# A change to a kernel

A Trainium2 kernel in raw Bass. Each change is traced through the code before it is run; then its result is given, and at the end why.

## The inputs

From the reference program:

~~~python
kernel_name = 'mk_perceiver_d1_seqx_r4_75c85e'
~~~

The reference program's inputs, by name, type and shape:

~~~text
x: float32 [2, 64, 256]
ctx_1024: float32 [2, 1024, 256]
L0_xattn_Wq: float32 [256, 256]
L0_xattn_Wk: float32 [256, 256]
L0_xattn_Wv: float32 [256, 256]
L0_xattn_gru_wih: float32 [768, 256]
L0_xattn_gru_whh: float32 [768, 256]
L0_xattn_gru_bih: float32 [768]
L0_xattn_gru_bhh: float32 [768]
L0_xattn_slot_norm_w: float32 [256]
L0_xattn_input_norm_w: float32 [256]
L0_ffn_Wg: float32 [256, 8]
L0_ffn_bg: float32 [8]
L0_ffn_W1: float32 [8, 256, 1024]
L0_ffn_b1: float32 [8, 1024]
L0_ffn_W2: float32 [8, 1024, 256]
L0_ffn_b2: float32 [8, 256]
L0_ffn_gamma: float32 [256]
L0_ffn_beta: float32 [256]
~~~

## The kernel

This version passes the check below.

~~~python
from contextlib import ExitStack
import concourse.bass as bass
from concourse import mybir
F32 = mybir.dt.float32
I32 = mybir.dt.int32
U32 = mybir.dt.uint32
ALU = mybir.AluOpType
ACT = mybir.ActivationFunctionType
AX_X = mybir.AxisListType.X
P = 128
RSQRT_SEED = float(0x5F3759DF - (1 << 22) - (1 << 31))
PI = 3.1415927410125732
class Steps:
    def __init__(self, sem):
        self.sem, self.base, self.local, self.turn, self.per_turn = sem, 0, 0, None, 0
    def after(self, instruction):
        instruction.then_inc(self.sem, 1)
        self.local += 1
        return self.local
    def count(self, local):
        if self.turn is None:
            return self.base + local
        return self.turn * self.per_turn + (self.base + local)
    def enter(self, turn, per_turn):
        self.base, self.local, self.turn, self.per_turn = self.base + self.local, 0, turn, per_turn
    def leave(self, turns):
        assert self.local == self.per_turn, (self.local, self.per_turn)
        self.base, self.local, self.turn = self.base + turns * self.per_turn, 0, None
def perceiver_layer(nc, x, ctx, attn_w, gru_w, expert_w, cols, rows, b2, out):
    B, M, D = ctx.shape
    T = x.shape[0]
    K = T // B
    C = D // P
    E = expert_w.shape[0]
    MT = M // P
    FC = (expert_w.shape[2] // (2 * C)) // P
    FF = FC * P
    G = 3 * C
    TURNS = 3
    HEADS = 16
    DK = D // HEADS
    RMS_EPS, SUM_EPS, LN_EPS, GATE_EPS = 1e-6, 1e-6, 1e-5, 1e-8
    SCALE = float(D) ** -0.5
    assert T == P and B == 2 and C == 2
    W_SLOT, W_IN = 0, C
    B_IH = 2 * C
    B_HH = B_IH + G
    B1 = B_HH + G
    WG = B1 + E * FC
    NCOLS = WG + C * E
    R_IN, R_BG, R_GAMMA, R_BETA = 0, D, D + E, 2 * D + E
    NROWS = 3 * D + E
    assert cols.shape[1] == NCOLS and rows.shape[1] == NROWS
    with ExitStack() as stack:
        def sb(name, shape, dt=F32):
            return stack.enter_context(nc.sbuf_tensor(name, shape, dt))
        def sem(name):
            return stack.enter_context(nc.semaphore(name))
        bank = [None] * 8
        scores_ps = stack.enter_context(nc.psum_tensor("scores_ps", [P, MT, B, T], F32))
        gates_ps = stack.enter_context(nc.psum_tensor("gates_ps", [P, 4 * C, T], F32))
        for i in range(4):
            bank[i] = scores_ps[:, i * MT // 4:(i + 1) * MT // 4, :, :].rearrange("p t b k -> p (t b k)")
        for i in range(2):
            bank[4 + i] = gates_ps[:, i * 2 * C:(i + 1) * 2 * C, :].rearrange("p g k -> p (g k)")
        for i in (6, 7):
            bank[i] = stack.enter_context(nc.psum_tensor(f"bank{i}", [P, 512], F32))[:, :]
        def inside(area):
            at = [0]
            def place(shape):
                n = 1
                for k in shape[1:]:
                    n *= k
                assert at[0] + n <= area.shape[1]
                view = area[:, at[0]:at[0] + n]
                at[0] += n
                if len(shape) == 3:
                    view = view.rearrange("p (a b) -> p a b", a=shape[1])
                return view
            return place
        w1w2 = sb("w1w2", [P, E, 2 * C * FF])
        ctx_n = sb("ctx_n", [P, B, MT, D + 1])
        ctx_t = sb("ctx_t", [P, C, B * M])
        aw = sb("aw", [P, 3, C, D])
        gw = sb("gw", [P, 2, C, G * P])
        w_qk = sb("w_qk", [P, C, D])
        w_vi = sb("w_vi", [P, C, G * P])
        colv = sb("colv", [P, NCOLS])
        rowv = sb("rowv", [P, NROWS])
        b2s = sb("b2s", [E, D])
        xs = sb("xs", [P, D])
        xn = sb("xn", [P, D])
        ident = sb("ident", [P, P])
        ones = sb("ones", [P, P])
        same_batch = sb("same_batch", [P, P])
        same_slot = sb("same_slot", [P, P])
        slots = sb("slots", [P, C, T])
        attn = sb("attn", [P, MT, B, K])
        mx = sb("mx", [P, MT, B])
        den = sb("den", [P, MT, B])
        loop_tile = inside(aw[:, :, :, :].rearrange("p w c d -> p (w c d)"))
        sq = loop_tile([P, C, T])
        q_t = loop_tile([P, C, T])
        rz = loop_tile([P, 2 * C, T])
        hh = loop_tile([P, C, T])
        hq = loop_tile([P, C, T])
        rh = sb("rh", [P, C, T])
        nn = sb("nn", [P, C, T])
        u_n = sb("u_n", [P, D])
        u_t = sb("u_t", [P, C, T])
        rs_v = sb("rs_v", [P, T])
        rs_y = sb("rs_y", [P, T])
        rs_a = sb("rs_a", [P, T])
        c_v = sb("c_v", [P, 1])
        c_inv = sb("c_inv", [P, 1])
        b_rz = sb("b_rz", [P, 2 * C])
        b_hn = sb("b_hn", [P, C])
        ms = sb("ms", [P, B, MT])
        ms_v = sb("ms_v", [P, MT])
        ms_y = sb("ms_y", [P, MT])
        ms_a = sb("ms_a", [P, MT])
        r_ctx = sb("r_ctx", [P, B, MT])
        st6 = sb("st6", [P, 6])
        mv = sb("mv", [P, 2])
        s_v = sb("s_v", [P, 1])
        s_y = sb("s_y", [P, 1])
        s_a = sb("s_a", [P, 1])
        rstd = sb("rstd", [P, 1])
        later = inside(ctx_t[:, :, :].rearrange("p c m -> p (c m)"))
        x1 = later([P, D])
        red = later([P, DK])
        m_t = sb("m_t", [DK, P])
        ang = later([P, P])
        mixw = later([P, P])
        row_sum = sb("row_sum", [P, 1])
        row_inv = sb("row_inv", [P, 1])
        x2 = later([P, D])
        xf_t = later([P, C, T])
        gl = later([P, E])
        g8 = later([P, 8])
        gneg = later([P, 1])
        gsum = later([P, 1])
        ginv = later([P, 1])
        gtop = later([P, 8])
        gix = sb("gix", [P, 8], U32)
        gixf = later([P, 8])
        iota = sb("iota", [P, E])
        pick = later([P, 2, E])
        cw = later([P, E])
        cw_t = sb("cw_t", [E, P])
        h_t = later([P, 4, T])
        acc = later([P, D])
        fin = later([P, D])
        x_in, cols_in, rows_in, b2_in = sem("x_in"), sem("cols_in"), sem("rows_in"), sem("b2_in")
        aw_in, wih_in, whh_in = sem("aw_in"), sem("wih_in"), sem("whh_in")
        ctx_in = [[sem(f"ctx_in{b}_{h}") for h in range(2)] for b in range(B)]
        expert_in = [sem(f"expert_in{e}") for e in range(E)]
        out_done = sem("out_done")
        pool_step, consts_ready = sem("pool_step"), sem("consts_ready")
        vec_step = sem("vec_step")
        ln_ready = sem("ln_ready")
        ctx_sq = sem("ctx_sq")
        r_ready = sem("r_ready")
        ctx_n_act, ctx_n_vec = sem("ctx_n_act"), sem("ctx_n_vec")
        pair_t = sem("pair_t")
        pair_act, pair_vec = sem("pair_act"), sem("pair_vec")
        x_t = sem("x_t")
        w_qk_done, w_vi_done = sem("w_qk_done"), sem("w_vi_done")
        w_qk_out = sem("w_qk_out")
        w_vi_vec, w_vi_act = sem("w_vi_vec"), sem("w_vi_act")
        slots_ready = sem("slots_ready")
        sq_ready = sem("sq_ready")
        ssq_ready = sem("ssq_ready")
        q_raw = sem("q_raw")
        gh_ready = sem("gh_ready")
        q_ready = sem("q_ready")
        scores_ready = sem("scores_ready")
        shifted = sem("shifted")
        exp_ready = sem("exp_ready")
        attn_ready = sem("attn_ready")
        u_raw = sem("u_raw")
        u_n_ready = sem("u_n_ready")
        u_turned = sem("u_turned")
        u_ready = sem("u_ready")
        gx_ready = sem("gx_ready")
        r_gate = sem("r_gate")
        z_gate = sem("z_gate")
        n_pre = sem("n_pre")
        n_ready = sem("n_ready")
        slots_back = sem("slots_back")
        red_ready, m_raw, m_ready, ang_raw = sem("red_ready"), sem("m_raw"), sem("m_ready"), sem("ang_raw")
        ang_ready, sin_ready, sin2_ready, mix_exp, mix_ready = (
            sem("ang_ready"), sem("sin_ready"), sem("sin2_ready"), sem("mix_exp"), sem("mix_ready"))
        mixed = sem("mixed")
        xf_ready = sem("xf_ready")
        gate_raw, gate_ready, gate_exp, cw_ready, cw_turned, cw_t_ready, bias2 = (
            sem("gate_raw"), sem("gate_ready"), sem("gate_exp"), sem("cw_ready"), sem("cw_turned"),
            sem("cw_t_ready"), sem("bias2"))
        hidden, gelu_done, down_done, y_ready, y_folded = (
            sem("hidden"), sem("gelu_done"), sem("down_done"), sem("y_ready"), sem("y_folded"))
        fin_ready = sem("fin_ready")
        r_ps = bank[6][:, 0:C * T].rearrange("p (c k) -> p c k", c=C)
        q_ps = bank[6][:, C * T:2 * C * T].rearrange("p (c k) -> p c k", c=C)
        z_ps = gates_ps[:, 0:C, :]
        hn_ps = gates_ps[:, 2 * C:3 * C, :]
        xn_ps = gates_ps[:, 3 * C:4 * C, :]
        u_ps = bank[7][:, 0:D + 1]
        ut_ps = bank[7][:, 0:C * T].rearrange("p (c k) -> p c k", c=C)
        ssq_ps = bank[7][:, 512 - T:512]
        GROUPS = 4
        GT = MT // GROUPS
        def group(tile, g):
            return tile[:, g * GT:(g + 1) * GT]
        def own_scores(g):
            v = group(scores_ps, g).rearrange("p t b (h k) -> p t (b h) k", h=B)
            return v[:, :, 0:B * B:B + 1, :]
        pair_banks = [4, 5, 7]
        PAIRS = B * MT // 2
        def context_tile(b, t):
            return ctx_n[:, b, t, 0:D].rearrange("p (c m) -> p c m", c=C)
        def squares_at(b, t):
            o = (b * MT + t) * P
            return ctx_t[:, :, o:o + P]
        def pair_act_count(j):
            return j // 2 + 1
        def pair_vec_count(j):
            return (j + 1) // 2
        block = stack.enter_context(nc.Block())
        @block.sync
        def _(sp):
            sp.dma_start(xs[:, :], x[:, :]).then_inc(x_in, 16)
            sp.dma_start(colv[:, :], cols[:, :]).then_inc(cols_in, 16)
            sp.dma_start(aw[:, :, :, :], attn_w[:, :, :, :]).then_inc(aw_in, 16)
            def load_context(b):
                src = ctx[b].rearrange("(p t) d -> p t d", t=MT)
                for h in range(2):
                    part = slice(h * MT // 2, (h + 1) * MT // 2)
                    sp.dma_start(ctx_n[:, b, part, 0:D], src[:, part, :]).then_inc(ctx_in[b][h], 16)
            load_context(0)
            sp.dma_start(gw[:, 0, :, :], gru_w[:, 0, :, :]).then_inc(wih_in, 16)
            load_context(1)
            sp.dma_start(gw[:, 1, :, :], gru_w[:, 1, :, :]).then_inc(whh_in, 16)
            sp.dma_start(rowv[:, :], rows.to_broadcast([P, NROWS])).then_inc(rows_in, 16)
            sp.dma_start(b2s[:, :], b2[:, :]).then_inc(b2_in, 16)
            for e in range(E):
                sp.dma_start(w1w2[:, e, :], expert_w[e]).then_inc(expert_in[e], 16)
            sp.wait_ge(fin_ready, 1)
            sp.dma_start(out[:, :], fin[:, :]).then_inc(out_done, 16)
            sp.wait_ge(out_done, 16)
        @block.gpsimd
        def _(pool):
            def diagonal(m, base):
                return pool.affine_select(out=m[:, :], in_=m[:, :], compare_op=ALU.not_equal, fill=1.0,
                                          base=base, pattern=[[-1, P]], channel_multiplier=1)
            pool.memset(ident[:, :], 0.0).then_inc(pool_step, 1)
            pool.wait_ge(pool_step, 1)
            diagonal(ident, 0).then_inc(consts_ready, 1)
            pool.memset(ones[:, :], 1.0).then_inc(consts_ready, 1)
            pool.memset(ctx_n[:, :, :, D:D + 1], 1.0).then_inc(consts_ready, 1)
            pool.memset(same_batch[:, :], 0.0).then_inc(pool_step, 1)
            pool.memset(same_slot[:, :], 0.0).then_inc(pool_step, 1)
            pool.wait_ge(pool_step, 3)
            for b in range(B):
                pool.memset(same_batch[b * K:(b + 1) * K, b * K:(b + 1) * K], 1.0).then_inc(consts_ready, 1)
            pool.wait_ge(consts_ready, 3 + B)
            for i, base in enumerate((0, K, -K)):
                diagonal(same_slot, base).then_inc(pool_step, 1)
                pool.wait_ge(pool_step, 4 + i)
            pool.iota(iota[:, :], pattern=[[1, E]], base=0, channel_multiplier=0,
                      allow_small_or_imprecise_dtypes=True).then_inc(consts_ready, 1)
        CONSTS = 3 + B + 1
        @block.scalar
        def _(act):
            for b in range(B):
                for t in range(1, MT, 2):
                    act.wait_ge(ctx_in[b][t * 2 // MT], 16)
                    last = act.activation(squares_at(b, t), context_tile(b, t), ACT.Square,
                                          accum_out=ms[:, b, t:t + 1])
                last.then_inc(ctx_sq, 1)
                act.wait_ge(r_ready, b + 1)
                for t in range(1, MT, 2):
                    act.activation(ctx_n[:, b, t, 0:D], ctx_n[:, b, t, 0:D], ACT.Copy,
                                   scale=r_ctx[:, b, t:t + 1]).then_inc(ctx_n_act, 1)
                for j in range(b * MT // 2, (b + 1) * MT // 2, 2):
                    act.wait_ge(pair_t, j + 1)
                    src = bank[pair_banks[j % 3]].rearrange("p (c m) -> p c m", c=C)
                    act.activation(ctx_t[:, :, j * 2 * P:(j + 1) * 2 * P], src, ACT.Copy).then_inc(pair_act, 1)
                if b == 0:
                    act.wait_ge(w_vi_done, 1)
                    act.wait_ge(cols_in, 16)
                    act.activation(w_vi[:, 0, :], scores_ps[:, 0:3, :, :].rearrange("p t b k -> p (t b k)"),
                                   ACT.Copy, scale=colv[:, W_IN:W_IN + 1]).then_inc(w_vi_act, 1)
            with act.Fori(0, TURNS) as turn:
                for c in range(C):
                    act.wait_ge(slots_ready, turn * C + (c + 1))
                    act.activation(sq[:, c, :], slots[:, c, :], ACT.Square).then_inc(sq_ready, 1)
                for g in range(GROUPS):
                    act.wait_ge(shifted, turn * GROUPS + (g + 1))
                    act.activation(group(attn, g), group(attn, g), ACT.Exp).then_inc(exp_ready, 1)
                act.wait_ge(gx_ready, turn * 3 + 1)
                for c in range(C):
                    last = act.activation(rz[:, c, :], r_ps[:, c, :], ACT.Tanh, scale=0.5, bias=b_rz[:, c:c + 1])
                last.then_inc(r_gate, 1)
                act.wait_ge(n_pre, turn + 1)
                act.activation(nn[:, :, :], nn[:, :, :], ACT.Tanh).then_inc(n_ready, 1)
                act.wait_ge(gx_ready, turn * 3 + 3)
                for c in range(C):
                    act.activation(rz[:, C + c, :], z_ps[:, c, :], ACT.Tanh, scale=0.5,
                                   bias=b_rz[:, C + c:C + c + 1]).then_inc(z_gate, 1)
            act.wait_ge(ang_ready, 1)
            act.activation(ang[:, :], ang[:, :], ACT.Sin, scale=0.5).then_inc(sin_ready, 1)
            act.wait_ge(sin2_ready, 1)
            act.activation(mixw[:, :], mixw[:, :], ACT.Exp).then_inc(mix_exp, 1)
            act.wait_ge(gate_ready, 1)
            act.activation(gl[:, :], gl[:, :], ACT.Exp, bias=gneg[:, 0:1], accum_out=gsum[:, 0:1])\
               .then_inc(gate_exp, 1)
            for n in range(E * FC):
                act.wait_ge(hidden, n + 1)
                if n >= 4:
                    act.wait_ge(down_done, n - 3)
                act.activation(h_t[:, n % 4, :], bank[n % 4][:, 0:T], ACT.Gelu,
                               bias=colv[:, B1 + n:B1 + n + 1]).then_inc(gelu_done, 1)
        @block.tensor
        def _(pe):
            pe.wait_ge(consts_ready, 3)
            pe.wait_ge(ln_ready, 1)
            for c in range(C):
                last = pe.transpose(q_ps[:, c, :], xn[:, c * P:(c + 1) * P], ident[:, :])
            last.then_inc(x_t, 1)
            pe.wait_ge(aw_in, 16)
            for i in range(C):
                for c in range(C):
                    last = pe.matmul(bank[3][:, i * D:(i + 1) * D], aw[:, 0, c, i * P:(i + 1) * P],
                                     aw[:, 1, c, :], start=(c == 0), stop=(c == C - 1))
            last.then_inc(w_qk_done, 1)
            def turn_pair(j):
                b, t = divmod(2 * j, MT)
                pe.wait_ge(ctx_n_vec, b * MT // 2 + t // 2 + 1)
                pe.wait_ge(ctx_n_act, b * MT // 2 + t // 2 + 1)
                if j >= 3:
                    if (j - 3) % 2:
                        pe.wait_ge(pair_vec, pair_vec_count(j - 3))
                    else:
                        pe.wait_ge(pair_act, pair_act_count(j - 3))
                for c in range(C):
                    for k in range(2):
                        o = (2 * c + k) * P
                        last = pe.transpose(bank[pair_banks[j % 3]][:, o:o + P],
                                            ctx_n[:, b, t + k, c * P:(c + 1) * P], ident[:, :])
                last.then_inc(pair_t, 1)
            pe.wait_ge(wih_in, 16)
            for i in range(C):
                for o, g0, g1 in ((0, 0, 2 * C), (2 * C, 2 * C, G)) if i == 0 else ((0, 0, C), (C, C, G)):
                    at = i * G + o
                    dst = bank[at * P // 512][:, at * P % 512:at * P % 512 + (g1 - g0) * P]
                    for c in range(C):
                        last = pe.matmul(dst, aw[:, 2, c, i * P:(i + 1) * P], gw[:, 0, c, g0 * P:g1 * P],
                                         start=(c == 0), stop=(c == C - 1))
                last.then_inc(w_vi_done, 1)
            for j in range(PAIRS):
                turn_pair(j)
            pe.wait_ge(w_qk_out, 1)
            pe.wait_ge(whh_in, 16)
            pe.wait_ge(pair_act, PAIRS // 2)
            pe.wait_ge(pair_vec, PAIRS // 2)
            with pe.Fori(0, TURNS) as turn:
                def hidden_gate(gate, dst):
                    for i in range(C):
                        g = gate * C + i
                        for c in range(C):
                            last = pe.matmul(dst[:, i, :], gw[:, 1, c, g * P:(g + 1) * P], slots[:, c, :],
                                             start=(i == 0 and c == 0), stop=False, skip_group_check=True)
                    return last
                pe.wait_ge(slots_ready, (turn + 1) * C)
                hidden_gate(0, r_ps)
                pe.wait_ge(sq_ready, (turn + 1) * C)
                for c in range(C):
                    last = pe.matmul(ssq_ps, ones[:, :], sq[:, c, :], start=(c == 0), stop=(c == C - 1))
                last.then_inc(ssq_ready, 1)
                for i in range(C):
                    for c in range(C):
                        last = pe.matmul(q_ps[:, i, :], w_qk[:, c, i * P:(i + 1) * P], slots[:, c, :],
                                         start=False, stop=(c == C - 1), skip_group_check=True)
                last.then_inc(q_raw, 1)
                hidden_gate(2, hn_ps).then_inc(gh_ready, 1)
                hidden_gate(1, z_ps)
                pe.wait_ge(w_vi_act, 1)
                pe.wait_ge(w_vi_vec, 1)
                pe.wait_ge(q_ready, turn + 1)
                for g in range(GROUPS):
                    for t in range(g * GT, (g + 1) * GT):
                        for b in range(B):
                            for c in range(C):
                                o = (b * MT + t) * P
                                last = pe.matmul(scores_ps[:, t, b, :], ctx_t[:, c, o:o + P], q_t[:, c, :],
                                                 start=(c == 0), stop=(c == C - 1))
                    last.then_inc(scores_ready, 1)
                for g in range(GROUPS):
                    pe.wait_ge(attn_ready, turn * GROUPS + (g + 1))
                    for t in range(g * GT, (g + 1) * GT):
                        for b in range(B):
                            last = pe.matmul(u_ps[b * K:(b + 1) * K, :], attn[:, t, b, :], ctx_n[:, b, t, :],
                                             start=(t == 0), stop=(t == MT - 1))
                last.then_inc(u_raw, 1)
                pe.wait_ge(u_n_ready, turn + 1)
                for c in range(C):
                    last = pe.transpose(ut_ps[:, c, :], u_n[:, c * P:(c + 1) * P], ident[:, :])
                last.then_inc(u_turned, 1)
                pe.wait_ge(u_ready, turn + 1)
                for gate, dst in ((0, r_ps), (2, xn_ps), (1, z_ps)):
                    for i in range(C):
                        g = gate * C + i
                        for c in range(C):
                            last = pe.matmul(dst[:, i, :], w_vi[:, c, g * P:(g + 1) * P], u_t[:, c, :],
                                             start=False, stop=(c == C - 1), skip_group_check=True)
                    last.then_inc(gx_ready, 1)
            pe.wait_ge(slots_ready, (TURNS + 1) * C)
            for c in range(C):
                last = pe.transpose(bank[6][:, c * P:(c + 1) * P], slots[:, c, :], ident[:, :])
            last.then_inc(slots_back, 1)
            pe.wait_ge(consts_ready, CONSTS)
            pe.wait_ge(red_ready, 1)
            pe.matmul(bank[7][0:DK, 0:P], red[:, :], same_slot[:, :], start=True, stop=True).then_inc(m_raw, 1)
            pe.wait_ge(m_ready, 1)
            pe.matmul(bank[7][:, P:2 * P], m_t[:, :], m_t[:, :], start=True, stop=True).then_inc(ang_raw, 1)
            pe.wait_ge(mix_ready, 1)
            pe.matmul(bank[6][:, 0:D], mixw[:, :], xn[:, :], start=True, stop=True).then_inc(mixed, 1)
            pe.wait_ge(ln_ready, 3)
            for c in range(C):
                last = pe.transpose(bank[7][:, c * T:(c + 1) * T], xn[:, c * P:(c + 1) * P], ident[:, :])
            last.then_inc(x_t, 1)
            pe.wait_ge(xf_ready, 1)
            for c in range(C):
                last = pe.matmul(bank[6][:, 0:E], xf_t[:, c, :], colv[:, WG + c * E:WG + (c + 1) * E],
                                 start=(c == 0), stop=(c == C - 1))
            last.then_inc(gate_raw, 1)
            def up(n):
                e, f = divmod(n, FC)
                if f == 0:
                    pe.wait_ge(expert_in[e], 16)
                if n >= 4:
                    pe.wait_ge(gelu_done, n - 3)
                for c in range(C):
                    last = pe.matmul(bank[n % 4][:, 0:T], w1w2[:, e, c * FF + f * P:c * FF + (f + 1) * P],
                                     xf_t[:, c, :], start=(c == 0), stop=(c == C - 1))
                last.then_inc(hidden, 1)
            def down(n):
                e, f = divmod(n, FC)
                pe.wait_ge(gelu_done, n + 1)
                if f == 0 and e >= 2:
                    pe.wait_ge(y_folded, e - 1)
                o = C * FF + f * D
                last = pe.matmul(bank[4 + e % 2][:, 0:D], h_t[:, n % 4, :], w1w2[:, e, o:o + D],
                                 start=(f == 0), stop=(f == FC - 1))
                last.then_inc(down_done, 1)
            LAG = 2
            for n in range(E * FC + LAG):
                if n < E * FC:
                    up(n)
                if n >= LAG:
                    down(n - LAG)
                if n == 6:
                    pe.wait_ge(cw_ready, 1)
                    pe.transpose(bank[7][0:E, 256:256 + P], cw[:, :], ident[:, :]).then_inc(cw_turned, 1)
                if n == 8:
                    pe.wait_ge(cw_t_ready, 1)
                    pe.wait_ge(b2_in, 16)
                    pe.matmul(bank[6][:, 256:256 + D], cw_t[:, :], b2s[:, :], start=True, stop=True)\
                      .then_inc(bias2, 1)
        @block.vector
        def _(dve):
            steps = Steps(vec_step)
            def step(instruction):
                dve.wait_ge(vec_step, steps.count(steps.after(instruction)))
            def rsqrt(mean, scale, eps, v, y, a, result):
                step(dve.tensor_scalar(v, mean, 0.5 * scale, 0.5 * eps, ALU.mult, ALU.add))
                step(dve.tensor_scalar(y.bitcast(I32), v.bitcast(I32), -0.5, RSQRT_SEED, ALU.mult, ALU.add))
                for n in range(3):
                    to = result if n == 2 else y
                    if v.shape[1] == 1:
                        step(dve.tensor_scalar(a, y, y, v, ALU.mult, ALU.mult))
                        step(dve.tensor_scalar(to, a, 1.5, y, ALU.subtract, ALU.mult))
                    else:
                        step(dve.tensor_tensor(a, y, y, ALU.mult))
                        step(dve.tensor_tensor(a, a, v, ALU.mult))
                        step(dve.scalar_tensor_tensor(out=to, in0=a, scalar=1.5, in1=y,
                                                      op0=ALU.subtract, op1=ALU.mult))
            def layernorm_stats(src):
                step(dve.bn_stats(st6[:, :], src))
                step(dve.bn_aggr(mv[:, :], st6[:, :]))
                rsqrt(mv[:, 1:2], 1.0, LN_EPS, s_v[:, :], s_y[:, :], s_a[:, :], rstd[:, :])
            def layernorm(dst, src):
                layernorm_stats(src)
                return dve.tensor_scalar(dst, src, mv[:, 0:1], rstd[:, 0:1], ALU.subtract, ALU.mult)
            dve.wait_ge(x_in, 16)
            layernorm(xn[:, :], xs[:, :]).then_inc(ln_ready, 1)
            dve.wait_ge(cols_in, 16)
            step(dve.tensor_tensor(b_rz[:, :], colv[:, B_IH:B_IH + 2 * C], colv[:, B_HH:B_HH + 2 * C], ALU.add))
            dve.tensor_scalar(b_rz[:, :], b_rz[:, :], 0.5, None, ALU.mult)
            dve.tensor_scalar(b_hn[:, :], colv[:, B_HH + 2 * C:B_HH + G], 0.5, None, ALU.mult)
            dve.wait_ge(x_t, 1)
            dve.tensor_copy(slots[:, :, :], q_ps).then_inc(slots_ready, C)
            def context_rms(b):
                for t in range(0, MT, 2):
                    dve.wait_ge(ctx_in[b][t * 2 // MT], 16)
                    last = dve.tensor_tensor_reduce(squares_at(b, t), context_tile(b, t), context_tile(b, t), 1.0, 0.0,
                                                    ALU.mult, ALU.add, ms[:, b, t:t + 1])
                step(last)
                dve.wait_ge(ctx_sq, b + 1)
                rsqrt(ms[:, b, :], 1.0 / D, RMS_EPS, ms_v[:, :], ms_y[:, :], ms_a[:, :], ms_a[:, :])
                dve.tensor_copy(r_ctx[:, b, :], ms_a[:, :]).then_inc(r_ready, 1)
                dve.wait_ge(r_ready, b + 1)
                for t in range(0, MT, 2):
                    dve.tensor_scalar(ctx_n[:, b, t, 0:D], ctx_n[:, b, t, 0:D], r_ctx[:, b, t:t + 1], None,
                                      ALU.mult).then_inc(ctx_n_vec, 1)
            def copy_pairs(b):
                for j in range(b * MT // 2 + 1, (b + 1) * MT // 2, 2):
                    dve.wait_ge(pair_t, j + 1)
                    src = bank[pair_banks[j % 3]].rearrange("p (c m) -> p c m", c=C)
                    dve.tensor_copy(ctx_t[:, :, j * 2 * P:(j + 1) * 2 * P], src).then_inc(pair_vec, 1)
            context_rms(0)
            context_rms(1)
            dve.wait_ge(w_vi_done, C)
            dve.tensor_scalar(w_vi[:, 1, :], scores_ps[:, 3:6, :, :].rearrange("p t b k -> p (t b k)"),
                              colv[:, W_IN + 1:W_IN + 2], None, ALU.mult).then_inc(w_vi_vec, 1)
            copy_pairs(0)
            copy_pairs(1)
            dve.wait_ge(w_qk_done, 1)
            dve.wait_ge(rows_in, 16)
            for i in range(C):
                last = dve.scalar_tensor_tensor(
                    out=w_qk[:, i, :], in0=bank[3][:, i * D:(i + 1) * D],
                    scalar=colv[:, W_SLOT + i:W_SLOT + i + 1], in1=rowv[:, R_IN:R_IN + D],
                    op0=ALU.mult, op1=ALU.mult)
            last.then_inc(w_qk_out, 1)
            def per_chunk(col):
                return col.unsqueeze(2).to_broadcast([P, C, T])
            def per_slot(tile):
                return tile.unsqueeze(3).to_broadcast([P, GT, B, K])
            def shift_scores(g, turn):
                mine = own_scores(g)
                dve.wait_ge(scores_ready, turn * GROUPS + (g + 1))
                step(dve.tensor_reduce(group(mx, g), mine, AX_X, ALU.max))
                dve.tensor_tensor(group(attn, g), mine, per_slot(group(mx, g)), ALU.subtract).then_inc(shifted, 1)
            def normalise(g, turn):
                dve.wait_ge(exp_ready, turn * GROUPS + (g + 1))
                step(dve.tensor_reduce(group(den, g), group(attn, g), AX_X, ALU.add))
                step(dve.reciprocal(group(den, g), group(den, g)))
                dve.tensor_tensor(group(attn, g), group(attn, g), per_slot(group(den, g)), ALU.mult)\
                   .then_inc(attn_ready, 1)
            with dve.Fori(0, TURNS) as turn:
                steps.enter(turn, STEPS_PER_TURN)
                dve.wait_ge(ssq_ready, turn + 1)
                rsqrt(ssq_ps, 1.0 / D, RMS_EPS, rs_v[:, :], rs_y[:, :], rs_a[:, :], rs_a[:, :])
                dve.wait_ge(q_raw, turn + 1)
                dve.scalar_tensor_tensor(out=q_t[:, :, :], in0=q_ps, scalar=SCALE,
                                         in1=rs_a[:, :].unsqueeze(1).to_broadcast([P, C, T]),
                                         op0=ALU.mult, op1=ALU.mult).then_inc(q_ready, 1)
                dve.wait_ge(gh_ready, turn + 1)
                step(dve.scalar_tensor_tensor(out=hh[:, :, :], in0=hn_ps, scalar=0.5,
                                              in1=per_chunk(b_hn[:, :]), op0=ALU.mult, op1=ALU.add))
                step(dve.tensor_tensor(hq[:, :, :], hh[:, :, :], per_chunk(colv[:, B_IH + 2 * C:B_IH + G]), ALU.add))
                for g in range(GROUPS):
                    shift_scores(g, turn)
                    if g >= 1:
                        normalise(g - 1, turn)
                normalise(GROUPS - 1, turn)
                dve.wait_ge(u_raw, turn + 1)
                step(dve.tensor_scalar(c_v[:, :], u_ps[:, D:D + 1], SUM_EPS, None, ALU.add))
                step(dve.reciprocal(c_inv[:, :], c_v[:, :]))
                dve.tensor_scalar(u_n[:, :], u_ps[:, 0:D], c_inv[:, 0:1], None, ALU.mult).then_inc(u_n_ready, 1)
                dve.wait_ge(u_turned, turn + 1)
                dve.tensor_copy(u_t[:, :, :], ut_ps).then_inc(u_ready, 1)
                dve.wait_ge(r_gate, turn + 1)
                step(dve.tensor_tensor(rh[:, :, :], rz[:, 0:C, :], hh[:, :, :], ALU.mult))
                dve.wait_ge(gx_ready, turn * 3 + 2)
                step(dve.tensor_tensor(nn[:, :, :], xn_ps, hq[:, :, :], ALU.add))
                dve.tensor_tensor(nn[:, :, :], nn[:, :, :], rh[:, :, :], ALU.add).then_inc(n_pre, 1)
                dve.wait_ge(n_ready, turn + 1)
                step(dve.tensor_tensor(hh[:, :, :], slots[:, :, :], nn[:, :, :], ALU.subtract))
                for c in range(C):
                    dve.wait_ge(z_gate, turn * C + (c + 1))
                    last = dve.scalar_tensor_tensor(out=hh[:, c, :], in0=rz[:, C + c, :], scalar=1.0,
                                                    in1=hh[:, c, :], op0=ALU.add, op1=ALU.mult)
                    steps.after(last)
                for c in range(C):
                    dve.wait_ge(vec_step, steps.count(steps.local - C + 1 + c))
                    dve.scalar_tensor_tensor(out=slots[:, c, :], in0=hh[:, c, :], scalar=0.5, in1=nn[:, c, :],
                                             op0=ALU.mult, op1=ALU.add).then_inc(slots_ready, 1)
            steps.leave(TURNS)
            dve.wait_ge(slots_back, 1)
            step(dve.tensor_tensor(x1[:, :], bank[6][:, 0:D], xs[:, :], ALU.add))
            step(layernorm(xn[:, :], x1[:, :]))
            dve.tensor_reduce(red[:, :], xn[:, :].rearrange("p (h k) -> p k h", h=HEADS), AX_X, ALU.add)\
               .then_inc(red_ready, 1)
            dve.wait_ge(m_raw, 1)
            dve.tensor_scalar(m_t[:, :], bank[7][0:DK, 0:P], 1.0 / (B * HEADS), None, ALU.mult).then_inc(m_ready, 1)
            dve.wait_ge(ang_raw, 1)
            dve.tensor_scalar(ang[:, :], bank[7][:, P:2 * P], PI, -PI, ALU.min, ALU.max).then_inc(ang_ready, 1)
            dve.wait_ge(sin_ready, 1)
            dve.tensor_tensor(mixw[:, :], ang[:, :], ang[:, :], ALU.mult).then_inc(sin2_ready, 1)
            dve.wait_ge(consts_ready, CONSTS)
            dve.wait_ge(mix_exp, 1)
            dve.tensor_tensor_reduce(mixw[:, :], mixw[:, :], same_batch[:, :], 1.0, 0.0, ALU.mult, ALU.add,
                                     row_sum[:, :]).then_inc(mix_ready, 1)
            dve.wait_ge(mix_ready, 1)
            step(dve.reciprocal(row_inv[:, :], row_sum[:, :]))
            dve.wait_ge(mixed, 1)
            step(dve.scalar_tensor_tensor(out=x2[:, :], in0=bank[6][:, 0:D], scalar=row_inv[:, 0:1],
                                          in1=x1[:, :], op0=ALU.mult, op1=ALU.add))
            layernorm(xn[:, :], x2[:, :]).then_inc(ln_ready, 2)
            dve.wait_ge(x_t, 2)
            dve.tensor_copy(xf_t[:, :, :], bank[7][:, 0:C * T].rearrange("p (c k) -> p c k", c=C))\
               .then_inc(xf_ready, 1)
            dve.wait_ge(gate_raw, 1)
            step(dve.tensor_tensor(gl[:, :], bank[6][:, 0:E], rowv[:, R_BG:R_BG + E], ALU.add))
            dve.tensor_reduce(gneg[:, :], gl[:, :], AX_X, ALU.max, negate=True).then_inc(gate_ready, 1)
            dve.wait_ge(gate_exp, 1)
            step(dve.reciprocal(ginv[:, :], gsum[:, :]))
            step(dve.tensor_scalar(gl[:, :], gl[:, :], ginv[:, 0:1], None, ALU.mult))
            step(dve.max(g8[:, :], gl[:, :]))
            step(dve.max_index(gix[:, :], g8[:, :], gl[:, :]))
            step(dve.tensor_copy(gixf[:, :], gix[:, :]))
            step(dve.tensor_scalar(gtop[:, 0:1], g8[:, 0:1], g8[:, 1:2], GATE_EPS, ALU.add, ALU.add))
            step(dve.reciprocal(gtop[:, 1:2], gtop[:, 0:1]))
            step(dve.tensor_scalar(gtop[:, 2:4], g8[:, 0:2], gtop[:, 1:2], None, ALU.mult))
            for i in range(2):
                step(dve.tensor_scalar(pick[:, i, :], iota[:, :], gixf[:, i:i + 1], gtop[:, 2 + i:3 + i],
                                       ALU.is_equal, ALU.mult))
            dve.tensor_tensor(cw[:, :], pick[:, 0, :], pick[:, 1, :], ALU.add).then_inc(cw_ready, 1)
            dve.wait_ge(cw_turned, 1)
            dve.tensor_copy(cw_t[:, :], bank[7][0:E, 256:256 + P]).then_inc(cw_t_ready, 1)
            dve.wait_ge(bias2, 1)
            dve.tensor_tensor(x2[:, :], x2[:, :], rowv[:, R_BETA:R_BETA + D], ALU.add)
            step(dve.tensor_copy(acc[:, :], bank[6][:, 256:256 + D]))
            dve.wait_ge(cw_ready, 1)
            for e in range(E):
                dve.wait_ge(down_done, FC * (e + 1))
                dve.scalar_tensor_tensor(out=acc[:, :], in0=bank[4 + e % 2][:, 0:D], scalar=cw[:, e:e + 1],
                                         in1=acc[:, :], op0=ALU.mult, op1=ALU.add).then_inc(y_folded, 1)
                dve.wait_ge(y_folded, e + 1)
            step(dve.bn_stats(st6[:, :], acc[:, :]))
            step(dve.bn_aggr(mv[:, :], st6[:, :]))
            dve.scalar_tensor_tensor(out=acc[:, :], in0=acc[:, :], scalar=mv[:, 0:1], in1=rowv[:, R_GAMMA:R_GAMMA + D],
                                     op0=ALU.subtract, op1=ALU.mult)
            rsqrt(mv[:, 1:2], 1.0, LN_EPS, s_v[:, :], s_y[:, :], s_a[:, :], rstd[:, :])
            dve.scalar_tensor_tensor(out=fin[:, :], in0=acc[:, :], scalar=rstd[:, 0:1], in1=x2[:, :],
                                     op0=ALU.mult, op1=ALU.add).then_inc(fin_ready, 1)
STEPS_PER_TURN = 32
def kernel(**inputs):
    import numpy as np
    import concourse.bacc as bacc
    from concourse.bass_utils import run_bass_kernel_spmd
    a = {k: np.asarray(v) for k, v in inputs.items()}
    B, K, D = a["x"].shape
    C = D // P
    E = a["L0_ffn_Wg"].shape[1]
    FF = a["L0_ffn_W1"].shape[2]
    def chunked(w):
        return w.reshape(-1, P, w.shape[-1]).transpose(1, 0, 2)
    def column(v):
        return v.reshape(-1, P).T
    x = a["x"].reshape(B * K, D)
    attn_w = np.stack([chunked(a[f"L0_xattn_W{n}"]) for n in "qkv"], axis=1)
    gru_w = np.stack([chunked(a[f"L0_xattn_gru_w{n}h"].T) for n in "ih"], axis=1)
    w1 = a["L0_ffn_W1"].reshape(E, C, P, FF).transpose(0, 2, 1, 3).reshape(E, P, C * FF)
    w2 = a["L0_ffn_W2"].reshape(E, FF // P, P, D).transpose(0, 2, 1, 3).reshape(E, P, C * FF)
    expert_w = np.concatenate([w1, w2], axis=2)
    cols = np.concatenate(
        [column(a["L0_xattn_slot_norm_w"]), column(a["L0_xattn_input_norm_w"]), column(a["L0_xattn_gru_bih"]),
         column(a["L0_xattn_gru_bhh"]), column(a["L0_ffn_b1"].reshape(-1)),
         chunked(a["L0_ffn_Wg"]).reshape(P, C * E)], axis=1)
    rows = np.concatenate([a["L0_xattn_input_norm_w"], a["L0_ffn_bg"], a["L0_ffn_gamma"], a["L0_ffn_beta"]])[None]
    arrays = {"in_x": x, "in_ctx": a["ctx_1024"], "in_attn_w": attn_w, "in_gru_w": gru_w,
              "in_expert_w": expert_w, "in_cols": cols, "in_rows": rows, "in_b2": a["L0_ffn_b2"]}
    arrays = {k: np.ascontiguousarray(v) for k, v in arrays.items()}
    nc = bacc.Bacc("TRN2", target_bir_lowering=False, num_devices=1)
    args = [nc.dram_tensor(n, v.shape, mybir.dt.from_np(v.dtype), kind="ExternalInput").ap()
            for n, v in arrays.items()]
    out = nc.dram_tensor("out", x.shape, F32, kind="ExternalOutput").ap()
    perceiver_layer(nc, *args, out)
    r = run_bass_kernel_spmd(nc, [arrays], core_ids=[0])
    return r.results[0]["out"].reshape(B, K, D)
~~~

## The check

Each version is built for the chip and then run in the instruction-level simulator with its race detector on. The run must end, and the outputs must be finite and agree with the reference within bounds. A version can fail by a data race, a semaphore race, a deadlock, NaN or inf, wrong values, a read of memory that it has not written, or a refusal by the build. The simulator fills memory that was never written with NaN and refuses most reads of bytes that still belong to an earlier tile. The race detector takes semaphore waits and drains, with what follows from them, as order. Queue order serves between TensorE's matmuls and transposes, except in the row-tile case below; on another engine it does not order a compute instruction's write after an earlier compute instruction's read, whatever the distance. It also counts as data races, when nothing orders them, two engines on one PSUM bank and 32-partition quadrant, reads included; two matmuls from different row tiles of one tiling mode into one bank and quadrant; and two Pool instructions in which different Q7 cores both read or both write the same 16 partitions, the cores being counted from each operand's start partition. A wait on an engine's compute instruction covers its earlier compute instructions. Most reads of SBUF or PSUM bytes last written under another tensor's name are refused, padding included.

## Change 1, to the kernel above

~~~diff
--- before.py
+++ after.py
@@ -271,25 +271,32 @@
         CONSTS = 3 + B + 1
         @block.scalar
         def _(act):
-            for b in range(B):
+            def context_squares(b):
                 for t in range(1, MT, 2):
                     act.wait_ge(ctx_in[b][t * 2 // MT], 16)
                     last = act.activation(squares_at(b, t), context_tile(b, t), ACT.Square,
                                           accum_out=ms[:, b, t:t + 1])
                 last.then_inc(ctx_sq, 1)
+            def context_scale(b):
                 act.wait_ge(r_ready, b + 1)
                 for t in range(1, MT, 2):
                     act.activation(ctx_n[:, b, t, 0:D], ctx_n[:, b, t, 0:D], ACT.Copy,
                                    scale=r_ctx[:, b, t:t + 1]).then_inc(ctx_n_act, 1)
+            def copy_pairs(b):
                 for j in range(b * MT // 2, (b + 1) * MT // 2, 2):
                     act.wait_ge(pair_t, j + 1)
                     src = bank[pair_banks[j % 3]].rearrange("p (c m) -> p c m", c=C)
                     act.activation(ctx_t[:, :, j * 2 * P:(j + 1) * 2 * P], src, ACT.Copy).then_inc(pair_act, 1)
-                if b == 0:
-                    act.wait_ge(w_vi_done, 1)
-                    act.wait_ge(cols_in, 16)
-                    act.activation(w_vi[:, 0, :], scores_ps[:, 0:3, :, :].rearrange("p t b k -> p (t b k)"),
-                                   ACT.Copy, scale=colv[:, W_IN:W_IN + 1]).then_inc(w_vi_act, 1)
+            context_squares(0)
+            context_scale(0)
+            context_squares(1)
+            copy_pairs(0)
+            context_scale(1)
+            copy_pairs(1)
+            act.wait_ge(w_vi_done, 1)
+            act.wait_ge(cols_in, 16)
+            act.activation(w_vi[:, 0, :], scores_ps[:, 0:3, :, :].rearrange("p t b k -> p (t b k)"),
+                           ACT.Copy, scale=colv[:, W_IN:W_IN + 1]).then_inc(w_vi_act, 1)
             with act.Fori(0, TURNS) as turn:
                 for c in range(C):
                     act.wait_ge(slots_ready, turn * C + (c + 1))
@@ -348,21 +355,22 @@
                         last = pe.transpose(bank[pair_banks[j % 3]][:, o:o + P],
                                             ctx_n[:, b, t + k, c * P:(c + 1) * P], ident[:, :])
                 last.then_inc(pair_t, 1)
-            pe.wait_ge(wih_in, 16)
-            for i in range(C):
-                for o, g0, g1 in ((0, 0, 2 * C), (2 * C, 2 * C, G)) if i == 0 else ((0, 0, C), (C, C, G)):
-                    at = i * G + o
-                    dst = bank[at * P // 512][:, at * P % 512:at * P % 512 + (g1 - g0) * P]
+            def combine(i):
+                for g0, g1 in ((0, 2 * C), (2 * C, G)) if i == 0 else ((0, C), (C, G)):
+                    at = (i * G + g0) * P
+                    dst = bank[at // 512][:, at % 512:at % 512 + (g1 - g0) * P]
                     for c in range(C):
                         last = pe.matmul(dst, aw[:, 2, c, i * P:(i + 1) * P], gw[:, 0, c, g0 * P:g1 * P],
                                          start=(c == 0), stop=(c == C - 1))
                 last.then_inc(w_vi_done, 1)
-            for j in range(PAIRS):
+            pe.wait_ge(wih_in, 16)
+            combine(0)
+            for j in range(PAIRS // 2):
                 turn_pair(j)
-            pe.wait_ge(w_qk_out, 1)
+            combine(1)
+            for j in range(PAIRS // 2, PAIRS):
+                turn_pair(j)
             pe.wait_ge(whh_in, 16)
-            pe.wait_ge(pair_act, PAIRS // 2)
-            pe.wait_ge(pair_vec, PAIRS // 2)
             with pe.Fori(0, TURNS) as turn:
                 def hidden_gate(gate, dst):
                     for i in range(C):
@@ -373,10 +381,13 @@
                     return last
                 pe.wait_ge(slots_ready, (turn + 1) * C)
                 hidden_gate(0, r_ps)
+                pe.wait_ge(pair_act, PAIRS // 2)
+                pe.wait_ge(pair_vec, PAIRS // 2)
                 pe.wait_ge(sq_ready, (turn + 1) * C)
                 for c in range(C):
                     last = pe.matmul(ssq_ps, ones[:, :], sq[:, c, :], start=(c == 0), stop=(c == C - 1))
                 last.then_inc(ssq_ready, 1)
+                pe.wait_ge(w_qk_out, 1)
                 for i in range(C):
                     for c in range(C):
                         last = pe.matmul(q_ps[:, i, :], w_qk[:, c, i * P:(i + 1) * P], slots[:, c, :],
@@ -472,19 +483,31 @@
             steps = Steps(vec_step)
             def step(instruction):
                 dve.wait_ge(vec_step, steps.count(steps.after(instruction)))
-            def rsqrt(mean, scale, eps, v, y, a, result):
-                step(dve.tensor_scalar(v, mean, 0.5 * scale, 0.5 * eps, ALU.mult, ALU.add))
-                step(dve.tensor_scalar(y.bitcast(I32), v.bitcast(I32), -0.5, RSQRT_SEED, ALU.mult, ALU.add))
+            def rsqrt(mean, scale, eps, v, y, a, result, signals=None, meanwhile=()):
+                meanwhile = list(meanwhile)
+                def newton_step(instruction):
+                    n = steps.after(instruction)
+                    if meanwhile:
+                        meanwhile.pop(0)()
+                    dve.wait_ge(vec_step, steps.count(n))
+                newton_step(dve.tensor_scalar(v, mean, 0.5 * scale, 0.5 * eps, ALU.mult, ALU.add))
+                newton_step(dve.tensor_scalar(y.bitcast(I32), v.bitcast(I32), -0.5, RSQRT_SEED, ALU.mult, ALU.add))
                 for n in range(3):
+                    if v.shape[1] == 1:
+                        newton_step(dve.tensor_scalar(a, y, y, v, ALU.mult, ALU.mult))
+                    else:
+                        newton_step(dve.tensor_tensor(a, y, y, ALU.mult))
+                        newton_step(dve.tensor_tensor(a, a, v, ALU.mult))
                     to = result if n == 2 else y
                     if v.shape[1] == 1:
-                        step(dve.tensor_scalar(a, y, y, v, ALU.mult, ALU.mult))
-                        step(dve.tensor_scalar(to, a, 1.5, y, ALU.subtract, ALU.mult))
+                        last = dve.tensor_scalar(to, a, 1.5, y, ALU.subtract, ALU.mult)
                     else:
-                        step(dve.tensor_tensor(a, y, y, ALU.mult))
-                        step(dve.tensor_tensor(a, a, v, ALU.mult))
-                        step(dve.scalar_tensor_tensor(out=to, in0=a, scalar=1.5, in1=y,
-                                                      op0=ALU.subtract, op1=ALU.mult))
+                        last = dve.scalar_tensor_tensor(out=to, in0=a, scalar=1.5, in1=y,
+                                                        op0=ALU.subtract, op1=ALU.mult)
+                    if n == 2 and signals is not None:
+                        last.then_inc(signals, 1)
+                    else:
+                        newton_step(last)
             def layernorm_stats(src):
                 step(dve.bn_stats(st6[:, :], src))
                 step(dve.bn_aggr(mv[:, :], st6[:, :]))
@@ -500,15 +523,17 @@
             dve.tensor_scalar(b_hn[:, :], colv[:, B_HH + 2 * C:B_HH + G], 0.5, None, ALU.mult)
             dve.wait_ge(x_t, 1)
             dve.tensor_copy(slots[:, :, :], q_ps).then_inc(slots_ready, C)
-            def context_rms(b):
+            def context_squares(b):
                 for t in range(0, MT, 2):
                     dve.wait_ge(ctx_in[b][t * 2 // MT], 16)
                     last = dve.tensor_tensor_reduce(squares_at(b, t), context_tile(b, t), context_tile(b, t), 1.0, 0.0,
                                                     ALU.mult, ALU.add, ms[:, b, t:t + 1])
-                step(last)
+                return steps.after(last)
+            def context_scale(b, squares):
+                dve.wait_ge(vec_step, squares)
                 dve.wait_ge(ctx_sq, b + 1)
-                rsqrt(ms[:, b, :], 1.0 / D, RMS_EPS, ms_v[:, :], ms_y[:, :], ms_a[:, :], ms_a[:, :])
-                dve.tensor_copy(r_ctx[:, b, :], ms_a[:, :]).then_inc(r_ready, 1)
+                rsqrt(ms[:, b, :], 1.0 / D, RMS_EPS, ms_v[:, :], ms_y[:, :], ms_a[:, :], r_ctx[:, b, :],
+                      signals=r_ready)
                 dve.wait_ge(r_ready, b + 1)
                 for t in range(0, MT, 2):
                     dve.tensor_scalar(ctx_n[:, b, t, 0:D], ctx_n[:, b, t, 0:D], r_ctx[:, b, t:t + 1], None,
@@ -518,12 +543,10 @@
                     dve.wait_ge(pair_t, j + 1)
                     src = bank[pair_banks[j % 3]].rearrange("p (c m) -> p c m", c=C)
                     dve.tensor_copy(ctx_t[:, :, j * 2 * P:(j + 1) * 2 * P], src).then_inc(pair_vec, 1)
-            context_rms(0)
-            context_rms(1)
-            dve.wait_ge(w_vi_done, C)
-            dve.tensor_scalar(w_vi[:, 1, :], scores_ps[:, 3:6, :, :].rearrange("p t b k -> p (t b k)"),
-                              colv[:, W_IN + 1:W_IN + 2], None, ALU.mult).then_inc(w_vi_vec, 1)
+            context_scale(0, context_squares(0))
+            squares = context_squares(1)
             copy_pairs(0)
+            context_scale(1, squares)
             copy_pairs(1)
             dve.wait_ge(w_qk_done, 1)
             dve.wait_ge(rows_in, 16)
@@ -533,6 +556,9 @@
                     scalar=colv[:, W_SLOT + i:W_SLOT + i + 1], in1=rowv[:, R_IN:R_IN + D],
                     op0=ALU.mult, op1=ALU.mult)
             last.then_inc(w_qk_out, 1)
+            dve.wait_ge(w_vi_done, C)
+            dve.tensor_scalar(w_vi[:, 1, :], scores_ps[:, 3:6, :, :].rearrange("p t b k -> p (t b k)"),
+                              colv[:, W_IN + 1:W_IN + 2], None, ALU.mult).then_inc(w_vi_vec, 1)
             def per_chunk(col):
                 return col.unsqueeze(2).to_broadcast([P, C, T])
             def per_slot(tile):
~~~

### Trace

1. The diff, in order.
 - ACT prologue: the per-batch loop becomes `context_squares(0)`, `context_scale(0)`, `context_squares(1)`, `copy_pairs(0)`, `context_scale(1)`, `copy_pairs(1)`, then the `w_vi[:, 0, :]` activation. It touches `ms`, `ctx_sq`, `r_ready`, `ctx_n`, `pair_act`, `w_vi_act` and `scores_ps[:, 0:3]`.
 - PE prologue: `combine(0)`, pairs 0 to 3, `combine(1)`, pairs 4 to 7. It touches banks 0, 1, 2, 4, 5, 7, `w_vi_done` and `pair_t`.
 - PE loop: the `pair_act`, `pair_vec` and `w_qk_out` waits move inside the loop.
 - DVE `rsqrt`: adds `signals` and `meanwhile`, on `vec_step` and `r_ready`.
 - DVE context part: squares are split from scale; the last Newton step writes `r_ctx` directly.
 - DVE: the `w_vi[:, 1, :]` read of `scores_ps[:, 3:6]` moves behind `copy_pairs(1)` and the `w_qk` scaling.

2. Sizes. `x` has T=128 rows, B=2, K=64, C=2, D=256, G=6. With the context named `ctx_1024`, M=1024, MT=8 and PAIRS=8. `scores_ps` is 8·2·128 = 2048 fp32 per partition, four banks of 512 columns, 256 columns per t.

3. ACT order against deadlock. `copy_pairs(0)` waits for `pair_t` 1 and 3. PE pairs 0 to 2 need only batch 0's `ctx_n_act` and `ctx_n_vec`, given by both `context_scale(0)`. Pair 3 waits `pair_act` 1, from ACT's copy of pair 0. DVE copies pairs 1 and 3 on `pair_t` 2 and 4, then needs `ctx_sq` 2, which ACT posts before `copy_pairs(0)`. Pair 4 asks for `ctx_n_vec` 5, `ctx_n_act` 5 and `pair_vec` 1, and pair 7 asks for `pair_act` 3, from ACT's pair 4. Every wait has a reachable increment, so no cycle forms.

4. Does a pair copy overwrite squares still in use? `squares_at(1, t)` occupies columns 1024 to 2047 of `ctx_t`; `copy_pairs(0)` writes 0 to 1023. Copies of pairs 4 to 7 follow `pair_t`, which follows `ctx_n_act` and `ctx_n_vec` of batch 1, hence both engines' squares. That closes it.

5. PE combine. `combine(0)`: g0=0 gives at=0, bank 0 columns 0:512; g0=2C gives at=512, bank 1 columns 0:256. `combine(1)`: at=768 gives bank 1 columns 256:512; at=1024 gives bank 2 columns 0:512. The second `start` in bank 1 clears bits of a finished group only, without touching its data. The placement agrees with the old formula.

6. Can ACT read bank 1 while `combine(1)` writes it? ACT asks only `w_vi_done` 1, but `copy_pairs(1)` has made it wait for `pair_t` 7 at j=6. That increment is on a TensorE instruction issued behind `combine(1)`, and matmuls complete in program order. The writes are finished by then. The same wait also protects `aw[:, 2]` before the loop tiles laid over `aw` are written.

7. Who else touches bank 1 at that time? ACT reads `scores_ps[:, 0:3, :, :]`, columns 0:768, that is bank 0 and bank 1 columns 0:256. DVE reads `scores_ps[:, 3:6, :, :]`, columns 768:1536, that is bank 1 columns 256:512 and bank 2. Both cover all 128 partitions. The Trainium skill's PSUM page counts ScalarE and VectorE reads on one bank and quadrant as a collision even with disjoint columns, so an order is required.

8. What ordered them before? ACT did its read at b == 0, then the squares of batch 1, then `last.then_inc(ctx_sq, 1)` to 2. DVE's `context_rms(1)` held `dve.wait_ge(ctx_sq, b + 1)` with 2 and came ahead of its `w_vi` read. ACT's read was therefore complete before DVE's.

9. Does the new code keep an order? ACT now posts `ctx_sq` 2 before its `w_vi` read, so that chain no longer covers it. DVE's waits after it are its own on `vec_step` and `r_ready` 2, then `pair_t` 6 and 8, `w_qk_done` 1, `rows_in` 16 and `w_vi_done` 2. Following `pair_t` 8 back: pair 7 needs `pair_act` 3 and `ctx_n_act` 8, both posted by ACT ahead of its `w_vi` activation. `w_qk_done` and `w_vi_done` come from PE instructions that wait on no later ACT work. No path from `w_vi_act` reaches DVE before its read; PE waits on it only inside the loop.

10. Is the opposite order present? ACT's last waits are `pair_t` 7, `w_vi_done` 1 and `cols_in` 16. None follows DVE's read, whose sole increment is `w_vi_vec`, awaited by PE alone. Neither direction is ordered. DVE's two `w_qk` operations in between add distance in time but no semaphore. The finding: two engines read bank 1, all quadrants, unordered.

11. `rsqrt`. `meanwhile` is always empty, so `newton_step` equals `step`. In the loop, steps number 2+3·3=11 as before, so `STEPS_PER_TURN` 32 still holds. With `signals=r_ready` the last step increments `r_ready` and not `vec_step`, and `local` is not raised either; counts agree. `dve.wait_ge(r_ready, b + 1)` orders the write of `r_ctx` before its reads on DVE; ACT waits the same value.

12. The split squares: `steps.after(last)` returns the count, batch 1's squares are awaited by `dve.wait_ge(vec_step, squares)` before `ms` is read, and `ctx_sq` 2 covers ACT's part. Nothing else increments `vec_step` in between.

13. Moved PE waits. `hidden_gate(0, r_ps)` uses bank 6 only, after `slots_ready` C, which covers DVE's read of `q_ps`, and after `whh_in`. `ssq_ps` in bank 7, and the gates in banks 4 and 5, come after `pair_act` 4 and `pair_vec` 4. `w_qk` is read after `w_qk_out`. Scores overwrite banks 0 to 3 after `w_vi_act`, `w_vi_vec` and `w_qk_out`. All closed.

14. Weighing. The remaining places close; the bank 1 reads of steps 7 to 10 stand unordered on every schedule, because the `ctx_sq` edge no longer follows ACT's read. A detector that takes waits and drains, with what follows from them, as order is expected to report a PSUM bank conflict between ACT's and DVE's `w_vi` instructions, even though the values would probably come out right.

Verdict before the run: it fails with a data race (chance of passing: 4 in 100).

### Result

The version failed with a data race.

~~~text
PsumBankConflict: PSUM bank conflict (core 0): DVE READ(scores_ps) and the earlier Activation READ(scores_ps) both use PSUM bank 1, partitions 0-31, and nothing orders them: the earlier instruction is Activation instruction #21 and engine DVE is only synchronized with Activation instructions through #19.
Prior Instruction I-140 : ACT Activation wait:S[cols_in]>=16 out=[dt.float32@w_vi_set:[[1536, 128], [1, 768]]] in=[dt.float32@scores_ps_set:[[2048, 128], [1, 768]], 0, dt.float32@colv_set+2:[[96, 128], [1, 1]], 0] func=ActivationFunctionType.Copy  update:S[w_vi_act]++1
Current Instruction I-1042 : DVE TensorScalarPtr wait:S[w_vi_done]>=2 out=[dt.float32@w_vi_set+768:[[1536, 128], [1, 768]]] in=[dt.float32@scores_ps_set+768:[[2048, 128], [1, 768]], dt.float32@colv_set+3:[[96, 128], [1, 1]]] op0=AluOpType.mult reverse0=False op1=AluOpType.bypass reverse1=False apply_transpose=False is_tensor_scalar_addr=False is_scalar_tensor_tensor=False is_tensor_tensor_scan=False negate_second_output=False  update:S[w_vi_vec]++1
~~~

## Trying a fix

Steps 7 to 10 found this: I-140 (Activation #21) and I-1042 (DVE) both read bank 1. DVE reaches only #19, pair 4's copy, known through `pair_act` 3. DVE must wait for `w_vi_act` 1 before I-1042, since the moved ACT read no longer precedes `ctx_sq` 2.

~~~diff
--- before.py
+++ after.py
@@ -558,4 +558,5 @@
             last.then_inc(w_qk_out, 1)
             dve.wait_ge(w_vi_done, C)
+            dve.wait_ge(w_vi_act, 1)
             dve.tensor_scalar(w_vi[:, 1, :], scores_ps[:, 3:6, :, :].rearrange("p t b k -> p (t b k)"),
                               colv[:, W_IN + 1:W_IN + 2], None, ALU.mult).then_inc(w_vi_vec, 1)
~~~

`w_vi_act` rises with the completion of ACT's bank 1 read, so DVE's read follows it on all quadrants. The new risk is a deadlock, but ACT needs only `pair_t` 7, `w_vi_done` 1 and `cols_in` 16, and none depends on DVE work behind the new wait. No count changes: `w_vi_act` still gets one increment, and PE's wait stays. The other moved waits close, so a hidden second fault is the small remaining risk. Chance of passing: 94 in 100.

The patched version passed the check.

The run confirms that, with `dve.wait_ge(w_vi_act, 1)`, this check reports no conflict, further race or deadlock; the patched version was not run on a chip. The patch cures the fault: the wait is on the increment of ACT's read itself. It rules out the overlap of the two `w_vi` scalings, ACT's activation and DVE's `tensor_scalar`, and takes back nothing else of the change. Mending it on ACT, with a wait for `w_vi_vec` 1 before its read, would order the pair the other way round.

## Why change 1 failed

The deciding rule stands in the check and in the Trainium skill's PSUM page: ScalarE and VectorE reads of one bank and quadrant collide even at disjoint columns. On a chip, overlap raises `PSUM_COLLISION` and mostly returns wrong data; whether these two overlap in time is not run. Before the change, ACT's read in the `b == 0` pass came ahead of batch 1's squares, and DVE's wait in `context_rms(1)` covered it.

The trace in hindsight. The forecast before the run was right, and by the real cause. Steps 7 to 10 decided it. Step 14's "the values would probably come out right" rested on a guess: the skill's PSUM page says colliding readers mostly get wrong data. The last claim about `aw` in step 6 names the wrong wait: the tiles over `aw[:, 2]` are `hh` and `hq`, which only DVE writes, and DVE's own wait for `w_vi_done` 2 protects that part of `aw`. The patched version's pass supports steps 3, 11, 12 and 13, and step 6 on bank 1, within the check, since it differs from the failing version only by the one wait: no deadlock, bad step count or further race was reported. It settles nothing about the chip.

To carry over. When an engine's PSUM access, reads included, is moved past a semaphore increment or a wait, list which other engines read or write the same bank and quadrant, even at other columns, and check that waits still order each such pair, in one direction or the other.
